# A change to a kernel

A Trainium2 kernel in Tile for eight cores. Each change is traced through the code before it is run; then its result is given, and at the end why.

## The inputs

From the reference program:

~~~python
kernel_name = 'mk_vit_tower_d1_tok_img512_r4_93eed6'
~~~

The reference program's inputs, by name, type and shape, before any split over the cores:

~~~text
x: bfloat16 [16, 3, 96, 96]
L0_tok_w: bfloat16 [128, 768]
L0_tok_b: bfloat16 [128]
L0_attn_w_q_u: bfloat16 [128, 512]
L0_attn_w_k_u: bfloat16 [128, 512]
L0_attn_w_v_u: bfloat16 [128, 512]
L0_attn_w_q_c: bfloat16 [128, 512]
L0_attn_w_k_c: bfloat16 [128, 512]
L0_attn_w_v_c: bfloat16 [128, 512]
L0_attn_w_out: bfloat16 [512, 128]
L0_ffn_Wg: bfloat16 [128, 8]
L0_ffn_W1: bfloat16 [8, 128, 512]
L0_ffn_b1: bfloat16 [8, 512]
L0_ffn_W2: bfloat16 [8, 512, 128]
L0_ffn_b2: bfloat16 [8, 128]
~~~

## The kernel

This version passes the check below.

~~~python
import concourse.bass as bass
from concourse import mybir
BF = mybir.dt.bfloat16
F32 = mybir.dt.float32
U32 = mybir.dt.uint32
ACT = mybir.ActivationFunctionType
ALU = mybir.AluOpType
AX = mybir.AxisListType
NEG = -1.0e30
EPS = 1e-5
EPS_HI = 0.0179443359375
EPS_LO = -5.5789947509765625e-05
def input_shard_spec():
    return {"x": (("core_a", "core_b", "hbm"), None, None, None)}
def kernel(tc, ins, outs):
    nc = tc.nc
    with (
        tc.sbuf_pool(name="sb", bufs=1) as sb,
        tc.psum_pool(name="ps", bufs=1) as ps,
        tc.manual_schedule(),
    ):
        _body(tc, nc, ins, outs, sb, ps)
def _body(tc, nc, ins, outs, sb, ps):
    x = ins["x"]
    out = outs[0]
    PE, DVE, AC, PL, SP = nc.tensor, nc.vector, nc.scalar, nc.gpsimd, nc.sync
    def f2(t):
        return t.rearrange("p a b -> p (a b)")
    def S(name, shape, dt=BF):
        return sb.tile(shape, dt, name=name)
    def P(name, shape, bank, dt=F32):
        return ps.tile(shape, dt, name=name, offset=bank * 2048)
    def mm(o, l, r, start, stop):
        PE.matmul(o, l, r, start=start, stop=stop, skip_group_check=True)
    w_sb = S("w_sb", [128, 784])
    x_sb = S("x_sb", [64, 12, 96])
    SP.dma_start(out=w_sb[:, 0:768], in_=ins["L0_tok_w"][:, :])
    xv = x[:, :, :, :].rearrange("b c (hp ph) w -> c b ph hp w", ph=16)
    ones1 = S("ones1", [128, 128])
    DVE.memset(ones1[:], 1.0)
    DVE.memset(x_sb[32:64].rearrange("p a b -> p (a b)").bitcast(U32), 0x3F803F80)
    def load_x(e, c, b):
        e.dma_start(out=x_sb[16 * c:16 * c + 16, 6 * b:6 * b + 6, :], in_=xv[c, b])
    load_x(AC, 0, 0)
    load_x(SP, 1, 0)
    load_x(AC, 2, 0)
    load_x(SP, 1, 1)
    load_x(AC, 2, 1)
    AC.preload_act_table_set("natural_log_exp_and_others")
    wts = {}
    for nme in ["k_u", "q_u", "v_u", "q_c", "k_c", "w_out", "v_c"]:
        if nme == "w_out":
            wo = S("wo", [128, 4, 128])
            SP.dma_start(out=wo[:], in_=ins["L0_attn_w_out"][:, :].rearrange("(c p) e -> p c e", p=128))
            continue
        wts[nme] = S("w" + nme, [128, 512])
        SP.dma_start(out=wts[nme][:], in_=ins["L0_attn_w_" + nme][:, :])
    w1 = S("w1", [128, 8, 512])
    w2 = S("w2", [128, 32, 128])
    w1v = ins["L0_ffn_W1"][:, :, :].rearrange("e d f -> d e f")
    w2v = ins["L0_ffn_W2"][:, :, :].rearrange("e (fb f) d -> f (e fb) d", f=128)
    SP.dma_start(out=w1[:], in_=w1v)
    SP.dma_start(out=w2[:], in_=w2v)
    ident = S("ident", [128, 128])
    cmat = S("cmat", [128, 129])
    mq = S("mq", [128, 128])
    onesm = S("onesm", [128, 128])
    zero1 = S("zero1", [128, 1])
    maskc = S("maskc", [128, 4, 36])
    masks = S("masks", [128, 4, 36])
    maska = S("maska", [128, 36])
    maskr = S("maskr", [128, 36])
    a_t = S("a_t", [128, 8, 64])
    vuT = S("vuT", [128, 4, 2, 64])
    p_bds = [S(f"p_bd{i}", [128, 4, 72]) for i in range(2)]
    vT = S("vT", [128, 4, 2, 64])
    sq = S("sq", [128, 2, 64])
    b1t = S("b1t", [128, 128])
    b2t = S("b2t", [128, 128])
    two72 = S("two72", [128, 72])
    epst = S("epst", [128, 1], F32)
    wg = S("wg", [128, 8])
    mhalf = S("mhalf", [72, 1], F32)
    PL.memset(mhalf[:], -0.5)
    DVE.memset(zero1[:], 0.0)
    DVE.memset(w_sb[:, 768:784], 0.0)
    DVE.memset(cmat[:, 128:129], 1.0 / 128)
    DVE.memset(epst[:], EPS)
    DVE.memset(onesm[:], 1.0 / 128)
    DVE.memset(sq[:], 0.0)
    PL.affine_select(
        out=ident[:], in_=ones1[:], pattern=[[-1, 128]], compare_op=ALU.is_equal,
        fill=0.0, base=0, channel_multiplier=1,
    )
    PL.dma_start(out=w_sb[:, 768:769], in_=ins["L0_tok_b"][:].unsqueeze(1))
    load_x(PL, 0, 1)
    PL.memset(b1t[:], 0.0)
    PL.dma_start(out=wg[:], in_=ins["L0_ffn_Wg"][:, :])
    PL.dma_start(out=b1t[0:32, :], in_=ins["L0_ffn_b1"][:, :].rearrange("e (fb f) -> (e fb) f", f=128))
    DVE.tensor_scalar(cmat[:, 0:128], ident[:], 1.0 / 128, None, ALU.subtract)
    mrs = S("mrs", [128, 72])
    epsr = S("epsr", [128, 1])
    DVE.memset(mrs[:], 0.0)
    DVE.memset(epsr[:], 0.0)
    DVE.memset(epsr[0:1], EPS_HI)
    DVE.memset(epsr[32:33], EPS_LO)
    DVE.memset(a_t[:], 0.0)
    for t in p_bds:
        DVE.memset(t[:], 0.0)
    DVE.memset(vT[:], 0.0)
    DVE.memset(vuT[:], 0.0)
    DVE.tensor_scalar(mq[:], ident[:], -0.25, None, ALU.mult)
    for im in range(2):
        sl = slice(64 * im, 64 * im + 64)
        PL.affine_select(
            out=masks[sl], in_=zero1[sl].unsqueeze(1).broadcast_to([64, 4, 36]),
            pattern=[[0, 4], [-1, 36]], compare_op=ALU.is_gt, fill=NEG, base=0, channel_multiplier=1,
        )
    for im in range(2):
        sl = slice(64 * im, 64 * im + 64)
        PL.affine_select(
            out=maska[sl], in_=ones1[sl, 0:36], pattern=[[1, 36]], compare_op=ALU.is_ge,
            fill=0.0, base=0, channel_multiplier=-1,
        )
    for im in range(2):
        sl = slice(64 * im, 64 * im + 64)
        PL.affine_select(
            out=maskc[sl], in_=zero1[sl].unsqueeze(1).broadcast_to([64, 4, 36]),
            pattern=[[0, 4], [-1, 36]], compare_op=ALU.is_ge, fill=NEG, base=0, channel_multiplier=1,
        )
    PL.memset(b2t[:], 0.0)
    PL.memset(two72[:], 2.0)
    PL.dma_start(out=b2t[0:8, :], in_=ins["L0_ffn_b2"][:, :])
    ndum = [0]
    def warm(n, bank):
        dm = P(f"dm{ndum[0]}", [128, 128], bank)
        ndum[0] += 1
        for _ in range(n):
            mm(dm[:], ones1[:], ones1[:], True, True)
    warm(20, 7)
    wT = S("wT", [64, 16, 129])
    wview = w_sb[:, :].rearrange("e (m q) -> e q m", q=16)
    qord = list(range(2, 16)) + [0, 1]
    g0 = 0
    for g, gn in enumerate([3, 3, 3, 3, 2, 2]):
        qs = qord[g0:g0 + gn]
        g0 += gn
        pw = P(f"pwT{g}", [64, 3, 129], g)
        for j, q in enumerate(qs):
            mm(pw[0:49, j, :], wview[:, q], cmat[:], True, True)
        dst = wT[0:49, qs[0]:qs[0] + len(qs), :]
        if g % 2 == 0:
            DVE.tensor_copy(dst, pw[0:49, 0:len(qs)])
        else:
            AC.copy(dst, pw[0:49, 0:len(qs)])
    xq = x_sb[:, :, :].rearrange("p bh (wp q) -> p q (bh wp)", q=16)
    hT = P("hT", [128, 72], 6)
    for i, q in enumerate(qord):
        mm(hT[:], wT[0:49, q, 0:128], xq[0:49, q], i == 0, i == 15)
    hc = S("hc", [128, 72])
    sqv = sq[:, :, 0:36]
    AC.copy(hc[:], hT[:])
    AC.activation(sqv, hT[:].rearrange("p (a b) -> p a b", a=2), ACT.Square)
    hlo = S("hlo", [128, 72])
    DVE.tensor_tensor(hlo[:], hT[:], hc[:], ALU.subtract)
    wgm = P("wgm", [128, 80], 3)
    mrp = wgm[0:1, 8:80]
    def mrow(i0, i1):
        for i in range(i0, i1):
            q = qord[i]
            mm(mrp, wT[0:49, q, 128:129], xq[0:49, q], i == 0, i == 15)
    mrow(0, 8)
    pj = {}
    def proj(nme, bank):
        pt = P("p" + nme, [128, 4, 72], bank)
        for blk in range(4):
            mm(pt[:, blk, :], wts[nme][:, 128 * blk:128 * blk + 128], hc[:], True, True)
        pj[nme] = pt
    proj("k_u", 0)
    varp = P("varp", [128, 73], 4)
    mm(varp[:, 0:72], onesm[:], sqv, True, True)
    mm(varp[:, 72:73], sq[:].rearrange("p a b -> p (a b)"), onesm[:, 0:1], True, True)
    proj("v_u", 1)
    proj("q_c", 5)
    proj("q_u", 2)
    proj("k_c", 6)
    lnv = S("lnv", [128, 73], F32)
    rst = S("rst", [128, 73], F32)
    AC.activation(lnv[:], varp[:], ACT.Ln, bias=epst[:])
    AC.activation(rst[:], lnv[:], ACT.Exp, scale=-0.5)
    rcol = rst[:, 72:73]
    qk = {n: S("s" + n, [128, 4, 72]) for n in ["k_u", "q_u", "q_c", "k_c"]}
    rb = rst[:, 0:72].unsqueeze(1).broadcast_to([128, 4, 72])
    DVE.tensor_scalar(qk["k_u"][:], pj["k_u"][:], 1.0 / 16, None, ALU.mult)
    DVE.tensor_copy(vuT[:, :, :, 0:36], pj["v_u"][:].rearrange("p a (b c) -> p a b c", b=2))
    DVE.tensor_tensor(qk["q_c"][:], pj["q_c"][:], rb, ALU.mult)
    DVE.tensor_tensor(qk["q_u"][:], pj["q_u"][:], rb, ALU.mult)
    wgc = S("wgc", [128, 9])
    DVE.memset(wgc[:, 8:9], 0.0)
    wgp = wgm[:, 0:8]
    mrow(8, 16)
    mm(wgp, cmat[:, 0:128], wg[:], True, True)
    AC.preload_act_table_set("exp_and_others")
    PL.tensor_scalar(maskr[:], maska[:], rcol, None, ALU.mult)
    womn = S("womn", [128, 4])
    wt = wo
    n = 128
    while n > 16:
        n //= 2
        nx = S(f"wt{n}", [128, 4, n], F32)
        PL.tensor_tensor(nx[:], wt[:, :, 0:n], wt[:, :, n:2 * n], ALU.add)
        wt = nx
    def scores(p, hp, lname, rname, start):
        for hh in range(4):
            for im in range(2):
                mm(
                    p[64 * im:64 * im + 36, 36 * hh:36 * hh + 36],
                    qk[lname][64 * hp:64 * hp + 64, hh, 36 * im:36 * im + 36],
                    qk[rname][64 * hp:64 * hp + 64, hh, 36 * im:36 * im + 36],
                    start, True,
                )
    sg = P("sg", [128, 2, 512], 0)
    for hp in range(2):
        mm(sg[:, hp, 0:144], ident[:], f2(masks[:]), True, False)
    aps = []
    for hp, bank in ((0, 5), (1, 4)):
        a = P(f"ap{hp}", [128, 144], bank)
        for hh in range(4):
            for im in range(2):
                mm(
                    a[64 * im:64 * im + 64, 36 * hh:36 * hh + 36],
                    vuT[64 * hp:64 * hp + 64, hh, im],
                    qk["q_c"][64 * hp:64 * hp + 64, hh, 36 * im:36 * im + 36],
                    True, True,
                )
        aps.append(a)
    for hp in range(2):
        scores(sg[:, hp, :], hp, "k_u", "q_u", False)
    th = S("th", [128, 2, 4, 36])
    for hp in range(2):
        AC.activation(f2(th[:, hp]), sg[:, hp, 0:144], ACT.Tanh, scale=rcol)
    for hp in range(2):
        DVE.tensor_tensor(
            a_t[:, 4 * hp:4 * hp + 4, 0:36],
            aps[hp][:].rearrange("p (b c) -> p b c", b=4),
            maskr[:].unsqueeze(1).broadcast_to([128, 4, 36]),
            ALU.mult,
        )
    DVE.tensor_copy(wgc[:, 0:8], wgp)
    wos = S("wos", [128, 4], F32)
    DVE.tensor_tensor(qk["k_c"][:], pj["k_c"][:], rb, ALU.mult)
    DVE.tensor_reduce(wos[:], wt[:], AX.X, ALU.add)
    DVE.tensor_scalar(womn[:], wos[:], -1.0 / 128, None, ALU.mult)
    gw = S("gw", [128, 68])
    b1c = gw[:, 0:32]
    wog = gw[:, 32:68].rearrange("p (e h) -> p h e", h=4)
    scp = []
    proj("v_c", 2)
    scp = [P(f"sc{hp}", [128, 144], (7, 2)[hp]) for hp in range(2)]
    mm(scp[0][:], ident[:], f2(maskc[:]), True, False)
    AC.copy(vT[:, :, :, 0:36], pj["v_c"][:].rearrange("p a (b c) -> p a b c", b=2))
    sus = []
    for hp, bank in ((0, 5), (1, 4)):
        su = P(f"su{hp}", [128, 4, 36], bank)
        sus.append(su)
    def s_u(hp, rhs, start):
        for hh in range(4):
            for im in range(2):
                sl = slice(64 * im, 64 * im + 64)
                mm(sus[hp][sl, hh, :], a_t[sl, 4 * hp + hh, :], rhs(sl, hh), start and hh == 0, not start)
    for hp in range(2):
        s_u(hp, lambda sl, hh: ones1[sl, 0:36], True)
    for hp in range(2):
        s_u(hp, lambda sl, hh: th[sl, hp, hh, :], False)
    wotp = P("wotp", [128, 4, 128], 0)
    for hh in range(4):
        mm(wotp[:, hh, :], wo[:, hh, :], ident[:], True, True)
    mm(scp[1][:], ident[:], f2(maskc[:]), True, False)
    for hp in range(2):
        scores(scp[hp], hp, "q_c", "k_c", False)
    t2 = S("t2", [128, 2, 144], F32)
    for hp in range(2):
        AC.activation(t2[:, hp], f2(sus[hp][:]), ACT.Tanh, scale=1.0 / 32)
    woT = S("woT", [128, 4, 128])
    AC.copy(woT[:], wotp[:])
    AC.copy(mrs[0:1], mrp)
    u = S("u", [128, 2, 144])
    for hp in range(2):
        DVE.scalar_tensor_tensor(u[:, hp], t2[:, hp], 1.0, f2(sus[hp][:]), ALU.add, ALU.mult)
    for hp in range(2):
        mm(scp[hp][:], mq[:], u[:, hp], False, True)
    vws = [S(f"vw{i}", [128, 4, 128]) for i in range(2)]
    vwps = []
    def vhead(hp, hh):
        return vT[64 * hp:64 * hp + 64, hh].rearrange("p a b -> p (a b)")
    def vout(hp):
        vwp = P(f"vwp{hp}", [128, 4, 128], hp)
        vwps.append(vwp)
        for hh in range(4):
            sl = slice(64 * hp, 64 * hp + 64)
            mm(vwp[:, hh, :], vhead(hp, hh), wo[sl, hh, :], True, False)
            mm(vwp[:, hh, :], vhead(hp, hh), womn[sl, hh:hh + 1].broadcast_to([64, 128]), False, True)
    vout(0)
    vout(1)
    gwp = P("gwp", [128, 64], 4)
    mm(gwp[:, 0:32], b1t[:], ident[:, 0:32], True, True)
    gwv = gwp[:, 32:64].rearrange("p (e h) -> p h e", h=4)
    for hh in range(4):
        mm(gwv[:, hh, :], woT[:, hh, :], wgc[:, 0:8], True, True)
    warm(8, 3)
    vgpt = [P(f"vgp{hp}", [128, 36], (6, 5)[hp]) for hp in range(2)]
    vgps = [t[:, 0:36].rearrange("p (h e) -> p h e", e=9) for t in vgpt]
    vwg = S("vwg", [128, 8, 9])
    m = S("m", [128, 2, 4], F32)
    d = S("d", [128, 2, 4, 36], F32)
    pe = S("pe", [128, 2, 4, 36])
    sm = S("sm", [128, 2, 4], F32)
    rs = S("rs", [128, 2, 4], F32)
    pn = S("pn", [128, 2, 4, 36])
    zv = [t[:].rearrange("p (h k) -> p h k", k=36) for t in scp]
    for hp in range(2):
        DVE.tensor_reduce(m[:, hp], zv[hp], AX.X, ALU.max)
    for hp in range(2):
        DVE.tensor_tensor(d[:, hp], zv[hp], m[:, hp].unsqueeze(2).broadcast_to([128, 4, 36]), ALU.subtract)
        AC.activation(pe[:, hp], d[:, hp], ACT.Exp, scale=0.125)
    AC.copy(gw[:, 0:64], gwp[:])
    DVE.tensor_scalar(gw[:, 64:68], wos[:], 1.0 / 128, None, ALU.mult)
    for hp in range(2):
        for hh in range(4):
            mm(vgps[hp][:, hh, :], vhead(hp, hh), wog[64 * hp:64 * hp + 64, hh, :], True, True)
    for hp in range(2):
        AC.activation(vws[hp][:], vwps[hp][:], ACT.Copy, scale=rcol)
    for hp in range(2):
        DVE.tensor_reduce(sm[:, hp], pe[:, hp], AX.X, ALU.add)
    for hp in range(2):
        DVE.reciprocal(rs[:, hp], sm[:, hp])
    for hp in range(2):
        DVE.tensor_tensor(pn[:, hp], pe[:, hp], rs[:, hp].unsqueeze(2).broadcast_to([128, 4, 36]), ALU.mult)
    accb = P("acc", [72, 384], 7)
    acc = accb[:, 0:129]
    def fill(n):
        for _ in range(n):
            mm(accb[:, 256:384], two72[:], ones1[:], False, False)
    mm(acc[:, 128:129], two72[:], epsr[:], True, True)
    mm(accb[:, 256:384], two72[:], ones1[:], True, False)
    mm(acc[:, 0:128], hc[:], ident[:], True, False)
    mm(acc[:, 0:128], hlo[:], ident[:], False, False)
    for hp in range(2):
        p_bd = p_bds[hp]
        ptps = [P(f"ptp{hp}{im}", [128, 4, 36], ((4, 3), (2, 0))[hp][im]) for im in range(2)]
        for im in range(2):
            for hh in range(4):
                mm(ptps[im][64 * im:64 * im + 36, hh, :], pn[:, hp, hh, :],
                   ident[:, 64 * im:64 * im + 36], True, True)
        DVE.tensor_copy(p_bd[0:36, :, 0:36], ptps[0][0:36])
        AC.copy(p_bd[64:100, :, 36:72], ptps[1][64:100])
    DVE.tensor_scalar(vwg[:, 0:4], vgps[0], rcol, None, ALU.mult)
    DVE.tensor_scalar(vwg[:, 4:8], vgps[1], rcol, None, ALU.mult)
    for h in range(8):
        mm(acc[:, 0:128], p_bds[h // 4][:, h % 4, :], vws[h // 4][:, h % 4, :], False, h == 7)
    lg = P("lg", [72, 9], 0)
    mm(lg[:], hc[:], wgc[:], True, False)
    mm(lg[:, 8:9], mrs[:], ones1[:, 0:1], False, False)
    for h in range(8):
        mm(lg[:], p_bds[h // 4][:, h % 4, :], vwg[:, h, :], False, h == 7)
    groups = [(1, 1, 3), (2, 2, 3), (4, 2, 3), (6, 1, 3), (2, 2, 3), (1, 1, 3), (4, 2, 2), (6, 1, 1)]
    b0s = [sum(nb * per for _, nb, per in groups[:i]) for i in range(len(groups))]
    fps = {}
    def region(gi):
        bank, nb, per = groups[gi]
        fps[gi] = P(f"f{gi}", [128, nb, 512], bank)
    def bias(gi, ks=None):
        bank, nb, per = groups[gi]
        if ks is None:
            region(gi)
        for k in ks or range(nb):
            s0 = b0s[gi] + k * per
            mm(fps[gi][:, k, 0:144 * per], b1t[:], ident[:, s0:s0 + per].unsqueeze(2).broadcast_to([128, per, 144]), True, False)
    def lay_bias(gi, ks=None):
        bank, nb, per = groups[gi]
        region(gi)
        for k in ks or range(nb):
            s0 = b0s[gi] + k * per
            DVE.tensor_copy(
                fps[gi][:, k, 0:144 * per].rearrange("p (a b) -> p a b", a=per),
                b1c[:, s0:s0 + per].unsqueeze(2).broadcast_to([128, per, 144]),
            )
    ss = S("ss", [72, 1], F32)
    sq2 = S("sq2", [72, 129])
    rs2 = S("rs2", [72, 1], F32)
    h2s = S("h2s", [72, 128])
    mx8 = S("mx8", [72, 8], F32)
    df = S("df", [72, 1], F32)
    idf = S("idf", [72, 72])
    dgt = S("dgt", [72, 72])
    hsr = S("hsr", [72, 128])
    hsn = S("hsn", [72, 128])
    xT = S("xT", [128, 2, 72])
    AC.activation(sq2[:], acc, ACT.Square, scale=128 ** -0.5, accum_out=ss[:])
    PL.tensor_tensor(rs2[:], ss[:], mhalf[:], ALU.pow)
    for gi in range(4):
        bias(gi)
    AC.copy(h2s[:], acc[:, 0:128])
    DVE.max(mx8[:], lg[:, 0:8])
    DVE.tensor_tensor(df[:], mx8[:, 0:1], mx8[:, 1:2], ALU.subtract)
    mcol = S("mcol", [72, 1], F32)
    DVE.tensor_copy(mcol[:], lg[:, 8:9])
    DVE.tensor_scalar(idf[:], ident[0:72, 0:72], df[:], 0.5, ALU.mult, ALU.mult)
    AC.activation(dgt[:], idf[:], ACT.Tanh, scale=rs2[:])
    DVE.tensor_scalar(hsr[:], h2s[:], rs2[:], 0.5, ALU.mult, ALU.mult)
    DVE.tensor_scalar(hsn[:], h2s[:], rs2[:], -0.5, ALU.mult, ALU.mult)
    AC.preload_act_table_set("gelu_and_others")
    xTp = P("xTp", [128, 2, 72], 0)
    for i in range(2):
        mm(xTp[:, i], hsr[:], ident[0:72, 0:72], True, False)
        mm(xTp[:, i], (hsr, hsn)[i][:], dgt[:], False, True)
    DVE.tensor_copy(xT[:], xTp[:])
    mdg = S("mdg", [72, 72])
    DVE.tensor_scalar(mdg[:], ident[0:72, 0:72], mcol[:], None, ALU.mult)
    def ffn1(gi):
        bank, nb, per = groups[gi]
        for j in range(nb * per):
            blk = b0s[gi] + j
            mm(fps[gi][:, j // per, 144 * (j % per):144 * (j % per) + 144],
               w1[:, blk // 4, 128 * (blk % 4):128 * (blk % 4) + 128], f2(xT[:]), False, True)
    gs = {}
    gv = {}
    def gelu(gi):
        bank, nb, per = groups[gi]
        n = nb * per
        g = S(f"g{gi}", [128, n, 144])
        AC.activation(g[:].rearrange("p (a b) c -> p a (b c)", a=nb), fps[gi][:, :, 0:144 * per], ACT.Gelu)
        gv[gi] = g
    accT = P("accT", [128, 72], 0)
    def ffn2(gi, j0=0):
        bank, nb, per = groups[gi]
        n = nb * per
        for j in range(j0, n):
            blk = b0s[gi] + j
            if gi < 5:
                mm(accT[:], w2[:, blk, :], gs[gi, j], blk == 0, blk == b0s[5] - 1)
            else:
                mm(acc[:, 0:128], gs[gi, j], w2[:, blk, :], False, False)
    def gsum(gi, j0=0, j1=None):
        j1 = j1 or gv[gi].shape[1]
        t = S(f"gs{gi}_{j0}", [128, j1 - j0, 72])
        DVE.tensor_tensor(t[:], gv[gi][:, j0:j1, 0:72], gv[gi][:, j0:j1, 72:144], ALU.add)
        for j in range(j0, j1):
            gs[gi, j] = t[:, j - j0, :]
    def both(gi, j, last):
        for i in range(2):
            mm(acc[:, 0:128], gv[gi][:, j, 72 * i:72 * i + 72], w2[:, b0s[gi] + j, :], False, last and i == 1)
    for gi in range(4):
        ffn1(gi)
        gelu(gi)
    mm(acc[:, 0:128], mdg[:], ones1[0:72, :], False, False)
    mm(acc[:, 0:128], two72[:], b2t[:], False, False)
    lay_bias(5)
    gsum(0)
    bias(4)
    ffn1(4)
    gelu(4)
    gsum(1)
    ffn1(5)
    gelu(5)
    gsum(2)
    lay_bias(6, [0])
    ffn2(0)
    ffn2(1)
    bias(6, [1])
    ffn1(6)
    lay_bias(7)
    gelu(6)
    ffn2(2)
    ffn1(7)
    gelu(7)
    gsum(3)
    ffn2(3)
    gsum(4, 0, 3)
    gsum(4, 3, 6)
    ffn2(4)
    both(5, 0, False)
    gsum(5, 1, 3)
    ffn2(5, 1)
    accS = S("accS", [128, 72])
    DVE.tensor_copy(accS[:], accT[:])
    gsum(6, 1, 4)
    both(6, 0, False)
    mm(acc[:, 0:128], accS[:], ident[:], False, False)
    both(7, 0, False)
    for j in range(1, 4):
        mm(acc[:, 0:128], gs[6, j], w2[:, b0s[6] + j, :], False, j == 3)
    ob = S("ob", [72, 128])
    AC.copy(ob[:], acc[:, 0:128])
    every = S("every", [36, 8, 256])
    with tc.collective(replica_groups=[list(range(8))], shared_outs=[every[:]], sems=1) as cc:
        (recv,) = cc.sems
        inc = cc.remote_dma_broadcast_einops(
            every[:], ob[:], remote_sem=recv, repeat="R (q two) f -> S q R (two f)", sizes={"two": 2}
        )
        cc.wait_inc(recv, inc, acquire=[every[:]])
    SP.dma_start(out=out[:, :, :].flatten().rearrange("(r q f) -> q r f", r=8, q=36), in_=every[:])
~~~

## The check

Each version is built for the chip and then run in the instruction-level simulator with its race detector on. The run must end, and the outputs must be finite and agree with the reference within bounds. A version can fail by a data race, a semaphore race, a deadlock, NaN or inf, wrong values, a read of memory that it has not written, or a refusal by the build. The simulator fills memory that was never written with NaN and refuses most reads of bytes that still belong to an earlier tile. Tile gives a tile its slot at its first write; tiles of one tag take their slots in the order in which the code first writes them, while other ready work may be reordered; a deadlock over slots is found when the kernel is built.

## Change 1, to the kernel above

~~~diff
--- before.py
+++ after.py
@@ -181,8 +181,8 @@
     mm(varp[:, 0:72], onesm[:], sqv, True, True)
     mm(varp[:, 72:73], sq[:].rearrange("p a b -> p (a b)"), onesm[:, 0:1], True, True)
     proj("v_u", 1)
+    proj("q_u", 2)
     proj("q_c", 5)
-    proj("q_u", 2)
     proj("k_c", 6)
     lnv = S("lnv", [128, 73], F32)
     rst = S("rst", [128, 73], F32)
@@ -193,8 +193,8 @@
     rb = rst[:, 0:72].unsqueeze(1).broadcast_to([128, 4, 72])
     DVE.tensor_scalar(qk["k_u"][:], pj["k_u"][:], 1.0 / 16, None, ALU.mult)
     DVE.tensor_copy(vuT[:, :, :, 0:36], pj["v_u"][:].rearrange("p a (b c) -> p a b c", b=2))
+    DVE.tensor_tensor(qk["q_u"][:], pj["q_u"][:], rb, ALU.mult)
     DVE.tensor_tensor(qk["q_c"][:], pj["q_c"][:], rb, ALU.mult)
-    DVE.tensor_tensor(qk["q_u"][:], pj["q_u"][:], rb, ALU.mult)
     wgc = S("wgc", [128, 9])
     DVE.memset(wgc[:, 8:9], 0.0)
     wgp = wgm[:, 0:8]
@@ -222,6 +222,15 @@
     sg = P("sg", [128, 2, 512], 0)
     for hp in range(2):
         mm(sg[:, hp, 0:144], ident[:], f2(masks[:]), True, False)
+    for hp in range(2):
+        scores(sg[:, hp, :], hp, "k_u", "q_u", False)
+    proj("v_c", 2)
+    scp = [P(f"sc{hp}", [128, 144], (7, 0)[hp]) for hp in range(2)]
+    def cmask(hp):
+        for im in range(2):
+            sl = slice(64 * im, 64 * im + 64)
+            mm(scp[hp][sl], ident[sl, sl], f2(maskc[sl]), True, False)
+    cmask(0)
     aps = []
     for hp, bank in ((0, 5), (1, 4)):
         a = P(f"ap{hp}", [128, 144], bank)
@@ -234,8 +243,6 @@
                     True, True,
                 )
         aps.append(a)
-    for hp in range(2):
-        scores(sg[:, hp, :], hp, "k_u", "q_u", False)
     th = S("th", [128, 2, 4, 36])
     for hp in range(2):
         AC.activation(f2(th[:, hp]), sg[:, hp, 0:144], ACT.Tanh, scale=rcol)
@@ -249,15 +256,6 @@
     DVE.tensor_copy(wgc[:, 0:8], wgp)
     wos = S("wos", [128, 4], F32)
     DVE.tensor_tensor(qk["k_c"][:], pj["k_c"][:], rb, ALU.mult)
-    DVE.tensor_reduce(wos[:], wt[:], AX.X, ALU.add)
-    DVE.tensor_scalar(womn[:], wos[:], -1.0 / 128, None, ALU.mult)
-    gw = S("gw", [128, 68])
-    b1c = gw[:, 0:32]
-    wog = gw[:, 32:68].rearrange("p (e h) -> p h e", h=4)
-    scp = []
-    proj("v_c", 2)
-    scp = [P(f"sc{hp}", [128, 144], (7, 2)[hp]) for hp in range(2)]
-    mm(scp[0][:], ident[:], f2(maskc[:]), True, False)
     AC.copy(vT[:, :, :, 0:36], pj["v_c"][:].rearrange("p a (b c) -> p a b c", b=2))
     sus = []
     for hp, bank in ((0, 5), (1, 4)):
@@ -272,12 +270,12 @@
         s_u(hp, lambda sl, hh: ones1[sl, 0:36], True)
     for hp in range(2):
         s_u(hp, lambda sl, hh: th[sl, hp, hh, :], False)
-    wotp = P("wotp", [128, 4, 128], 0)
+    cmask(1)
+    for hp in range(2):
+        scores(scp[hp], hp, "q_c", "k_c", False)
+    wotp = P("wotp", [128, 4, 128], 1)
     for hh in range(4):
         mm(wotp[:, hh, :], wo[:, hh, :], ident[:], True, True)
-    mm(scp[1][:], ident[:], f2(maskc[:]), True, False)
-    for hp in range(2):
-        scores(scp[hp], hp, "q_c", "k_c", False)
     t2 = S("t2", [128, 2, 144], F32)
     for hp in range(2):
         AC.activation(t2[:, hp], f2(sus[hp][:]), ACT.Tanh, scale=1.0 / 32)
@@ -287,6 +285,11 @@
     u = S("u", [128, 2, 144])
     for hp in range(2):
         DVE.scalar_tensor_tensor(u[:, hp], t2[:, hp], 1.0, f2(sus[hp][:]), ALU.add, ALU.mult)
+    gw = S("gw", [128, 68])
+    b1c = gw[:, 0:32]
+    wog = gw[:, 32:68].rearrange("p (e h) -> p h e", h=4)
+    DVE.tensor_reduce(wos[:], wt[:], AX.X, ALU.add)
+    DVE.tensor_scalar(womn[:], wos[:], -1.0 / 128, None, ALU.mult)
     for hp in range(2):
         mm(scp[hp][:], mq[:], u[:, hp], False, True)
     vws = [S(f"vw{i}", [128, 4, 128]) for i in range(2)]
@@ -294,7 +297,7 @@
     def vhead(hp, hh):
         return vT[64 * hp:64 * hp + 64, hh].rearrange("p a b -> p (a b)")
     def vout(hp):
-        vwp = P(f"vwp{hp}", [128, 4, 128], hp)
+        vwp = P(f"vwp{hp}", [128, 4, 128], (2, 1)[hp])
         vwps.append(vwp)
         for hh in range(4):
             sl = slice(64 * hp, 64 * hp + 64)
~~~

### Trace

1. The hunks, in diff order.
 - Projections: `proj("q_u", 2)` now precedes `proj("q_c", 5)`; banks 2 and 5.
 - DVE: the `q_u` multiply now precedes the `q_c` multiply.
 - After the `sg` mask: the `sg` scores, `proj("v_c", 2)`, the `scp` tiles (banks 7 and 0, formerly 7 and 2), the new `cmask`, and `cmask(0)`. All now stand before `aps`.
 - The old scores, `wos` reduce, `womn`, `gw` views, `v_c` projection and mask matmul leave their old places.
 - `cmask(1)` and both `scp` scores come before `wotp`, which moves from bank 0 to bank 1.
 - `gw`, `wos` and `womn` are now written after `u`.
 - `vwp0` moves from bank 0 to bank 2; `vwp1` stays in bank 1.

2. Projection swap. `pq_u` takes bank 2 after `pwT2`, and `pq_c` takes bank 5 after `pwT5`. Both `pwT` tiles were evacuated before `wT` could feed `hT`, hence before `hc`. The DVE swap follows the PE swap, and both multiplies need only `rst` and their own bank. Nothing crosses.

3. Moved `sg` scores. They read `qk["k_u"]` and `qk["q_u"]`, both written by DVE earlier in the text. The mask matmul `mm(sg[:, hp, 0:144], ident[:], f2(masks[:]), True, False)` still comes first, so the bits are set on all 144 columns and the scores add. `hp = 0` lands in bank 0 and `hp = 1` in bank 1. The tile needed `pk_u` and `pv_u` released by their DVE reads, which precede the `q_u` multiply on DVE.

4. `proj("v_c", 2)`. Bank 2 held `pq_u`, whose one reader is the `q_u` multiply. The scores just ahead on PE already depend on that multiply. `pv_c` is read by `AC.copy(vT...)`, after both `th` activations. Those need `sg`, whose scores are earlier on PE, and `rcol`, which AC wrote earlier, so the AC queue closes no loop with PE.

5. `cmask(0)`, run by hand.
 - `im = 0`: `ident[0:64, 0:64]`, `maskc[0:64]`, output partitions 0–63, 144 columns of bank 7.
 - `im = 1`: `ident[64:128, 64:128]`, `maskc[64:128]`, output partitions 64–127.
 - Stationary and moving operands start at the same partition, 0 or 64, and the output start gives column tile 0 or 64. These are legal tile positions.
 - Does the second start wipe the first half? The Trainium skill's PSUM page puts the clear at one bank times the quadrants written. The first clears quadrants 0–1 and the second quadrants 2–3, so each half keeps its mask.
 - The 64-by-64 identity blocks give the values that the full identity gave, since its off-diagonal blocks are zero.
 - `maskc` is written by PL from `zero1`, before `maskr` on that queue, so it never waits on this PE work.

6. Are the halves, being different row tiles in one bank, a collision? That page reports the measured error for different row tiles in one bank and one quadrant, and independence across quadrants for accumulation groups and for two different engines. It also quotes a stricter vendor wording for the whole bank. The kept `s_u` has the same shape: `sus[hp][sl, hh, :]` from `a_t[sl, ...]`, row and column tiles both following `im`, in one bank. The quadrants of `cmask` are disjoint, so the measured collision condition is not met.

7. A harder pair: `cmask(1)` with `im = 0` writes bank 0, partitions 0–63, from row tile 0. `scores(scp[1], 1, ...)` with `im = 0` writes partitions 0–35 of that bank from row tile 64. Can these overlap? Between them stand `cmask(1)` with `im = 1` and eight matmuls of `scores(scp[0], 0, ...)`. The first of the eight uses row tile 0, column tile 0, the same array cells as `cmask(1)` with `im = 0`, so it cannot stream before that one has streamed. The skill's TensorE page has matmuls start and complete in program order. The `scp[1]` scores therefore start behind it. Their `im = 1` blocks share row tile 64 with the mask half that they add to.

8. The same question for bank 7: `cmask(0)` with `im = 1` is row tile 64, and `scores(scp[0])` with `im = 1` is row tile 0. Between them come `aps`, the DVE write of `a_t`, and `s_u`, which waits on that DVE write. `aps` follow `cmask(0)` on PE, so this pair is ordered through DVE.

9. Bank 0 for `sc1`. `P("sc1", ..., 0)` is called while `sg` is live, but its first write is `cmask(1)`. `sg`'s last readers are the two `th` activations, and the `s_u` calls that read `th` precede `cmask(1)` on PE. `sc1` then lives through `zv[1]`: reduce and subtract on DVE. The next tile in bank 0 is `ptp11`, transposing `pn`, which comes after those reads. `lg` and `xTp` follow it.

10. Bank 1: `sg`, then `wotp`, then `vwp1`. `AC.copy(woT...)` reads `wotp` after the `t2` activations, which need only `sus`. `vout(1)` waits for that copy, and the PE work ahead of it needs `u`, `vT` and `womn`. No cycle appears. `f0` takes bank 1 after the `vws` activation.

11. Bank 2: `pv_c`, then `vwp0`, `ptp10`, then `f1`. `vout(0)` reads `vT` and so follows the copy that frees `pv_c`. `vws[0]` is copied on AC before any `ptp` evacuation there, so `ptp10` waits only on earlier work.

12. Moved names. `wos` is still allocated before its reduce, and `wt` is unchanged PL output. `womn` is written after `u` and first read in `vout`. `gw` is created before `AC.copy(gw[:, 0:64], ...)`, and `wog` and `b1c` are used later still. `qk["k_c"]` is multiplied on DVE before the moved scores. `mq @ u` adds onto mask plus scores, on bits set over all 128 partitions.

13. Forecast. No fault survived. The riskiest new access is the cross-row-tile addition in bank 0. It is closed by `scores(scp[hp], hp, "q_c", "k_c", False)` running `hp = 0` first on the row tile of the mask half in question. Residual doubt is how strictly two row tiles in one bank are judged. The version should pass.

Verdict before the run: it passes the check (chance of passing: 86 in 100).

### Result

The version failed with a data race.

~~~text
concourse.bass_interp.WorkerRaceCondition: Worker process crashed during simulation: 1 (exit code 1), 2 (exit code 1), 3 (exit code 1), 4 (exit code 1), 5 (exit code 1), 6 (exit code 1), 7 (exit code 1), 8 (exit code 1)
Worker 1 raised bass_rust.PsumBankConflict: PSUM bank conflict (core 0): PE WRITE(sc1_362) and the earlier PE WRITE(sc1_362) both use PSUM bank 0, partitions 0-31, and nothing orders them: the earlier instruction is PE instruction #328 and engine PE is only synchronized with PE instructions through #262. PSUM collision: two Tensor Engine matmuls from different row tiles (stationary operands at SBUF partitions 0 and 64, tiling mode 64x64) write the same PSUM bank quadrant (partitions 0-63 and 0-35) without ordering. The PE array runs different row tiles of one tiling mode concurrently; on trn2  [cut]
Prior Instruction I-426 :  PE Matmult out=[dt.float32@sc1_362_set:[[144, 64], [1, 144]]] in=[dt.bfloat16@maskc_137_set:[[144, 64], [1, 144]], dt.bfloat16@ident_132_set:[[128, 64], [1, 64]]] start_tensor_calc=True stop_tensor_calc=False tile_size=(64, 64) tile_position=(0, 0) ldweights=False  layer=timed_kernel
Current Instruction I-436 :  PE Matmult out=[dt.float32@sc1_362_set:[[144, 36], [1, 36]]] in=[dt.bfloat16@sk_c_312_set+18432:[[288, 64], [1, 36]], dt.bfloat16@sq_c_311_set+18432:[[288, 64], [1, 36]]] start_tensor_calc=False stop_tensor_calc=True tile_size=(64, 64) tile_position=(64, 0) ldweights=False  layer=timed_kernel
Prior Instruction Traceback:
File "kernel.py", line 22, in kernel
_body(tc, nc, ins, outs, sb, ps)
File "kernel.py", line 273, in _body
cmask(1)
File "kernel.py", line 232, in cmask
mm(scp[hp][sl], ident[sl, sl], f2(maskc[sl]), True, False)
File "kernel.py", line 34, in mm
~~~

## Trying a fix

The message pairs two unordered PE writes of `sc1` in bank 0, partitions 0-31. I-426, PE instruction #328, is `cmask(1)` with `im = 0`: row tile 0, partitions 0-63. I-436 is `scores(scp[1], 1, ...)` with `im = 0`: row tile 64, partitions 0-35. PE is synchronized only through #262; the text is then cut. Step 7 names the pair but takes queue order as sufficient. The added `mm(scp[hp][sl], ident[sl, sl], f2(maskc[sl]), True, False)` picks its row tile by `im`, while `scores` picks it by `hp`. A repair must put each bank's mask and scores on one row tile. Both halves of `maskc` are built alike, so the operands can follow `hp` while the output follows `im`. That also mends bank 7, whose `im = 1` pair has the same mismatch.

~~~diff
--- before.py
+++ after.py
@@ -230,5 +230,6 @@
         for im in range(2):
             sl = slice(64 * im, 64 * im + 64)
-            mm(scp[hp][sl], ident[sl, sl], f2(maskc[sl]), True, False)
+            rl = slice(64 * hp, 64 * hp + 64)
+            mm(scp[hp][sl], ident[rl, rl], f2(maskc[rl]), True, False)
     cmask(0)
     aps = []
~~~

Bank 7 now gets its masks and scores from row tile 0, and bank 0 from row tile 64, so queue order suffices. Each half still has its own quadrants cleared and receives the same mask values. The matmul count and memory stay unchanged. The new positions cross row and column tiles, as the kept scores already do. The remaining risk is a later conflict hidden behind this one, in the moved `wotp`, `vwp0` or `sc1` tiles; their earlier bank users are read before reuse. Chance of passing: 90 in 100.

The patched version passed the check.

The pass confirms that putting mask and scores of each `scp` tile on one row tile removes the reported conflict; the patched version was not run on a chip. The patch cures the fault and keeps the split mask and both banks. It gives up having the two mask halves on different row tiles. "That also mends bank 7" overstates: the mismatch there was already ordered through DVE, as step 8 traced, so no fault stood there. "A repair must put each bank's mask and scores on one row tile" is too strict as well: the full 128-row mask matmul of the version before, which passed, or a wait for the mask's completion before the scores, would also keep the pair from racing.

## Why change 1 failed

The rule that decides is in the message and on the PSUM page of the Trainium skill: queue order between TensorE writes of different row tiles of one tiling mode to one bank and quadrant is not ordering. Before the change, `mm(scp[1][:], ident[:], f2(maskc[:]), True, False)` used the full 128 rows, so it was not one of two 64-row tiles. A chip is exposed too: that page measured error 1004 at four or more fp32 columns per matmul, and these write 144 and 36. Whether the nine matmuls between would space the pair apart on a chip was not run.

The trace in hindsight. Step 7 found the exact pair and closed it wrongly. It argued that the first `scp[0]` score uses the same array cells as `cmask(1)` with `im = 0`, and that matmuls start and complete in program order, so that the `scp[1]` scores "start behind it". Starting behind is not starting after completion. Step 13 named this access as the riskiest and repeated the closure, that running `hp = 0` first settles it. The TensorE page shows matmuls of different tiles starting about 4 ns apart and overlapping, and the PSUM page leaves row-tile synchronization to software.

Step 8 asked of bank 7 what stands between the two writes and found a wait through DVE. The same question had no such answer for bank 0: `cmask(1)` and both `scores` calls are adjacent on PE. Step 6 compared the two mask halves only with each other; its finding of disjoint quadrants holds, as does step 8's ordering.

To carry over. When a full-array matmul into PSUM is split into row tiles, compare the row tile of each piece with that of every other matmul that writes the same bank and quadrant, accumulating or not. Where two of one tiling mode differ, put both on one row tile or require a wait for the earlier one's completion or an explicit drain, since PE program order alone does not order them.
